# A change to a kernel

A Trainium2 kernel in Tile for eight cores. Each change is traced through the code before it is run; then its result is given, and at the end why.

## The inputs

From the reference program:

~~~python
kernel_name = 'mk_seq_postln_d1_jaxref_r8_b1ae79'
_drawn_inputs = setup_float32
def setup_float32(seed: int=0):
    np.random.seed(seed)
    _w = jnp.asarray
    def _L0_attn_setup():
        import jax, jax.numpy as jnp
        import numpy as np
        D_MODEL = 256
        N_HEAD = 16
        HEAD_DIM = D_MODEL // N_HEAD
        SCALE = 1.0 / HEAD_DIM ** 0.5
        key = jax.random.key(0)
        kx, kq, kk, kv, ko = jax.random.split(key, 5)
        std = 1.0 / np.sqrt(D_MODEL)
        return {'x': jax.random.normal(kx, (2, 256, D_MODEL), dtype=jnp.float32), 'w_q': jax.random.normal(kq, (D_MODEL, D_MODEL), dtype=jnp.float32) * std, 'w_k': jax.random.normal(kk, (D_MODEL, D_MODEL), dtype=jnp.float32) * std, 'w_v': jax.random.normal(kv, (D_MODEL, D_MODEL), dtype=jnp.float32) * std, 'w_o': jax.random.normal(ko, (D_MODEL, D_MODEL), dtype=jnp.float32) * std}
    _L0_attn_in = _L0_attn_setup()
    def _L0_ffn_setup():
        import math
        import jax, jax.numpy as jnp
        import numpy as np
        NUM_EXPERTS = 8
        TOP_K = 2
        CAP_FACTOR = 1.25
        D_MODEL = 256
        D_HIDDEN = 1024
        B, S = (4, 256)
        key = jax.random.key(0)
        ks = jax.random.split(key, 6)
        x = jax.random.normal(ks[0], (B, S, D_MODEL), dtype=jnp.float32)
        gating_w = jax.random.normal(ks[1], (D_MODEL, NUM_EXPERTS), dtype=jnp.float32) * (1.0 / math.sqrt(D_MODEL))
        w1 = jax.random.normal(ks[2], (NUM_EXPERTS, D_MODEL, D_HIDDEN), dtype=jnp.float32) * (1.0 / math.sqrt(D_MODEL))
        b1 = jnp.zeros((NUM_EXPERTS, D_HIDDEN), dtype=jnp.float32)
        w2 = jax.random.normal(ks[3], (NUM_EXPERTS, D_HIDDEN, D_MODEL), dtype=jnp.float32) * (1.0 / math.sqrt(D_HIDDEN))
        b2 = jnp.zeros((NUM_EXPERTS, D_MODEL), dtype=jnp.float32)
        return {'x': x, 'gating_w': gating_w, 'w1': w1, 'b1': b1, 'w2': w2, 'b2': b2}
    _L0_ffn_in = _L0_ffn_setup()
    _d = {'L0_attn_x': _L0_attn_in['x'], 'L0_attn_w_q': _L0_attn_in['w_q'], 'L0_attn_w_k': _L0_attn_in['w_k'], 'L0_attn_w_v': _L0_attn_in['w_v'], 'L0_attn_w_o': _L0_attn_in['w_o'], 'L0_ffn_gating_w': _L0_ffn_in['gating_w'], 'L0_ffn_w1': _L0_ffn_in['w1'], 'L0_ffn_b1': _L0_ffn_in['b1'], 'L0_ffn_w2': _L0_ffn_in['w2'], 'L0_ffn_b2': _L0_ffn_in['b2']}
    _x0 = _d['L0_attn_x']
    _d['L0_attn_x'] = jax.random.normal(jax.random.fold_in(jax.random.key(0), 1), (16, 256, 256), dtype=_x0.dtype)
    del _x0
    return _d
def setup_float32(seed=0):
    import zlib
    import numpy as np
    out = dict(_drawn_inputs(seed))
    spreads = {'L0_ffn_b1': (0.0, 0.1), 'L0_ffn_b2': (0.0, 0.1)}
    factors = {}
    for name, (base, spread) in spreads.items():
        noise = np.random.default_rng([zlib.crc32(name.encode()), seed]).standard_normal(out[name].shape)
        drawn = base * np.exp(spread * noise) if base else spread * noise
        out[name] = jnp.asarray(drawn.astype(out[name].dtype))
    for name, factor in factors.items():
        out[name] = (out[name] * factor).astype(out[name].dtype)
    return out
def setup_inputs():
    return {k: jnp.asarray(v).astype(jnp.bfloat16) for k, v in setup_float32(0).items()}
~~~

## The kernel

This version passes the check below.

~~~python
import concourse.bass as bass
import concourse.tile as tile
from concourse import mybir
from concourse.libnrt import PhysicalAddress, get_dma_mask_from_physical, logical_to_physical_core_id
BF = mybir.dt.bfloat16
F32 = mybir.dt.float32
I32 = mybir.dt.int32
ACTF = mybir.ActivationFunctionType
OP = mybir.AluOpType
AX = mybir.AxisListType
NE = 8
SB = 96
CAP = 1280.0
def input_shard_spec():
    return {"L0_attn_x": (("core_a", "core_b", "hbm"), None, None)}
def kernel(tc, ins, outs):
    nc = tc.nc
    x_d = ins["L0_attn_x"][:, :, :].flatten_outer_dims()
    wq_d, wk_d, wv_d, wo_d = (ins["L0_attn_w_" + c] for c in "qkvo")
    gw_d = ins["L0_ffn_gating_w"]
    w1_d, b1_d, w2_d, b2_d = (ins["L0_ffn_" + c] for c in ("w1", "b1", "w2", "b2"))
    out_d = outs[0][:, :, :].flatten_outer_dims()
    from contextlib import ExitStack
    ctx = ExitStack()
    with ctx:
        cp = ctx.enter_context(tc.tile_pool(name="const", bufs=1))
        rp = ctx.enter_context(tc.tile_pool(name="rot", bufs=2))
        att = ExitStack()
        pa = att.enter_context(tc.psum_pool(name="ps_a", bufs=1))
        pools = {}
        def ct(name, shape, dt=BF):
            return cp.tile(shape, dt, name=name)
        x_tok = ct("x_tok", [128, 4, 256])
        xr = x_d.rearrange("(t p) d -> p t d", p=128)
        w_nat = {c: ct("wn_" + c, [128, 2, 256]) for c in "qkvo"}
        def wload(eng, c, d):
            eng.dma_start(out=w_nat[c][:], in_=d.rearrange("(t p) d -> p t d", p=128))
        nc.sync.dma_start(out=x_tok[:, 0:2], in_=xr[:, 0:2])
        wload(nc.scalar, "q", wq_d)
        wload(nc.sync, "k", wk_d)
        wload(nc.scalar, "v", wv_d)
        nc.sync.dma_start(out=x_tok[:, 2:4], in_=xr[:, 2:4])
        wload(nc.sync, "o", wo_d)
        gw_s = ct("gw_s", [128, 2, NE])
        nc.sync.dma_start(out=gw_s[:], in_=gw_d.rearrange("(k p) e -> p k e", p=128))
        b1_n = ct("b1_n", [64, 128])
        nc.sync.dma_start(out=b1_n[:], in_=b1_d.rearrange("e (m p) -> (e m) p", p=128))
        b2_s = ct("b2_s", [NE, 256])
        nc.sync.dma_start(out=b2_s[:], in_=b2_d[:, :])
        w1_s = [ct(f"w1_{e}", [128, 2, 1024]) for e in range(NE)]
        w2_s = [ct(f"w2_{e}", [128, 8, 256]) for e in range(NE)]
        for h in range(2):
            for e in range(4 * h, 4 * h + 4):
                nc.sync.dma_start(out=w1_s[e][:], in_=w1_d[e].rearrange("(k p) h -> p k h", p=128))
            for e in range(4 * h, 4 * h + 4):
                nc.sync.dma_start(out=w2_s[e][:], in_=w2_d[e].rearrange("(k p) d -> p k d", p=128))
            if h == 0:
                b2sel = ct("b2sel", [128, 6, 256])
                for e in range(NE):
                    r = 64 * (e % 2)
                    nc.sync.dma_start(out=b2sel[r:r + 64, e // 2, :], in_=b2_d[e:e + 1, :].to_broadcast([64, 256]))
                    r = 32 * (e % 4)
                    nc.sync.dma_start(out=b2sel[r:r + 32, 4 + e // 4, :], in_=b2_d[e:e + 1, :].to_broadcast([32, 256]))
        nc.scalar.preload_act_table_set("natural_log_exp_and_others")
        ident = ct("ident", [128, 128])
        nc.gpsimd.memset(ident[:], 1.0)
        nc.gpsimd.affine_select(out=ident[:], in_=ident[:], compare_op=OP.is_equal, fill=0.0, base=0,
                                pattern=[[-1, 128]], channel_multiplier=1)
        pmask = ct("pmask", [128, 2], F32)
        ptmp = ct("ptmp", [128, 8, 16], F32)
        nc.gpsimd.memset(ptmp[:], 0.25)
        nc.gpsimd.affine_select(out=ptmp[:], in_=ptmp[:], compare_op=OP.is_equal, fill=0.0, base=0,
                                pattern=[[-16, 8], [-1, 16]], channel_multiplier=1)
        for par in range(2):
            nc.vector.tensor_reduce(pmask[:, par:par + 1], ptmp[:].rearrange("p (j a) c -> p a j c", a=2)[:, par],
                                    AX.XY, OP.add)
        v1 = ct("v1", [128, 4, 16, 17])
        nc.gpsimd.memset(v1[:], 1.0)
        ones = ct("ones", [128, 128])
        nc.vector.memset(ones[:], 1.0)
        mean_m = ct("mean_m", [128, 128])
        nc.vector.memset(mean_m[:], 1.0 / 256)
        upper = ct("upper", [128, 128])
        nc.gpsimd.memset(upper[:], 1.0)
        nc.gpsimd.affine_select(out=upper[:], in_=upper[:], compare_op=OP.is_gt, fill=0.0, base=0,
                                pattern=[[1, 128]], channel_multiplier=-1)
        iota1 = ct("iota1", [128, SB])
        nc.gpsimd.iota(iota1[:], pattern=[[1, SB]], base=1, channel_multiplier=0, allow_small_or_imprecise_dtypes=True)
        tri = ct("tri", [128, 16], F32)
        nc.vector.memset(tri[:, 0:8], 1.0)
        nc.vector.memset(tri[:, 8:16], 0.0)
        eps_t = ct("eps_t", [128, 1], F32)
        nc.vector.memset(eps_t[:], 1e-5)
        xT = ct("xT", [128, 2, 2, 256])
        wT = {c: ct("wT_" + c, [128, 2, 256]) for c in "vo"}
        wqk = ct("wqk", [128, 2, 2, 2, 128])
        kT = ct("kT", [128, 2, 2, 256])
        qz = ct("qz", [128, 2, 2, 2, 256])
        o_tok = ct("o_tok", [128, 2, 2, 2, 128])
        oT = ct("oT", [128, 2, 2, 256])
        gwh = ct("gwh", [128, 2, NE])
        gwl = ct("gwl", [128, 2, NE])
        gwc = ct("gwc", [128, 2, NE], F32)
        g2 = ct("g2", [128, 2, NE])
        b1T = ct("b1T", [128, 64], F32)
        x1 = ct("x1", [128, 4, 256])
        lraw = ct("lraw", [128, 4, NE], F32)
        srt = ct("srt", [128, 4, NE], F32)
        mask = ct("mask", [128, 4, NE], F32)
        mask_b = ct("mask_b", [128, 4, NE])
        pm = ct("pm", [128, 4, NE], F32)
        pmx = ct("pmx", [128, 2, NE, SB])
        pos_s = ct("pos_s", [128, 4, NE], F32)
        Pa = ct("Pa", [128, 4, NE, 64])
        Pb = ct("Pb", [128, 4, NE, 32])
        wsl = ct("wsl", [128, 2, 6], F32)
        sel = ct("sel", [128, 6, NE], F32)
        nc.gpsimd.memset(sel[:], 0.0)
        for n in range(4):
            for j in range(2):
                nc.gpsimd.memset(sel[64 * j:64 * j + 64, n, 2 * n + j:2 * n + j + 1], 1.0)
        for n in range(2):
            for j in range(4):
                nc.gpsimd.memset(sel[32 * j:32 * j + 32, 4 + n, 4 * n + j:4 * n + j + 1], 1.0)
        weff = ct("weff", [128, 4, NE], F32)
        weff_b = ct("weff_b", [128, 4, NE])
        wT_s = ct("wT_s", [NE, 512])
        cnt_mine = ct("cnt_mine", [128, 3, NE], F32)
        nc.vector.memset(cnt_mine[:], 0.0)
        rz_all = ct("rz_all", [128, 2, 2, 2, 8], F32)
        cnt_all = ct("cnt_all", [128, 8, 3, NE], F32)
        mv = ct("mv", [128, 4, 2], F32)
        rstd = ct("rstd", [128, 4], F32)
        st6 = ct("st6", [128, 4, 6], F32)
        busy = {"a": 0.0, "d": 0.0}
        def dve(c):
            busy["d"] = max(busy["d"], busy["a"] - 1000) + c
            busy["a"] = max(busy["a"], busy["d"] - 2500)
        def pick(ca, cd):
            e = "a" if busy["a"] + ca <= busy["d"] + cd else "d"
            busy[e] += ca if e == "a" else cd
            lag = busy[e] - 2500
            for k in busy:
                busy[k] = max(busy[k], lag)
            return e
        def evac(*pairs, n):
            e = pick(len(pairs) * (51 + n / 1.2), len(pairs) * (65 + n / 0.96))
            for out, in_ in pairs:
                (nc.scalar.copy if e == "a" else nc.vector.tensor_copy)(out, in_)
        def evac_scale(*trips, n):
            e = pick(len(trips) * (144 + n / 1.2), len(trips) * (125 + n / 1.92))
            for out, in_, scale in trips:
                if e == "a":
                    nc.scalar.activation(out, in_, ACTF.Copy, scale=scale)
                else:
                    nc.vector.tensor_scalar(out, in_, scale, None, OP.mult)
        def evac_relu(*trips, n):
            e = pick(len(trips) * (144 + n / 1.2), len(trips) * (125 + n / 0.96))
            for out, in_, bias in trips:
                if e == "a":
                    nc.scalar.activation(out, in_, ACTF.Relu, bias=bias)
                else:
                    nc.vector.tensor_scalar(out, in_, bias, 0.0, OP.add, OP.max)
        def mt(shape, dt=F32):
            if "f" in pools:
                return pools["f"].tile(shape, dt, name="m", tag="m", bufs=2)
            return pa.tile(shape, dt, name="sc", tag="sc", bufs=6)
        def x_transpose(b, eng):
            pt = mt([128, 2, 256], BF)
            for k in range(2):
                for t in range(2):
                    nc.tensor.transpose(pt[:, k, t * 128:(t + 1) * 128], x_tok[:, 2 * b + t, k * 128:(k + 1) * 128], ident[:])
            eng(xT[:, b], pt[:])
        def w_transpose(c, eng):
            pt = mt([128, 2, 256], BF)
            for k in range(2):
                for et in range(2):
                    nc.tensor.transpose(pt[:, k, et * 128:(et + 1) * 128], w_nat[c][:, et, k * 128:(k + 1) * 128], ident[:])
            eng(wT[c][:], pt[:])
        def qk_transpose(et, act):
            if act:
                for i, c, eng in ((1, "q", nc.scalar.copy), (0, "k", nc.vector.tensor_copy)):
                    pt = mt([128, 2, 128], BF)
                    for k in range(2):
                        nc.tensor.transpose(pt[:, k, :], w_nat[c][:, et, k * 128:(k + 1) * 128], ident[:])
                    eng(wqk[:, et, i], pt[:])
            else:
                pt = mt([128, 2, 2, 128], BF)
                for i, c in enumerate("kq"):
                    for k in range(2):
                        nc.tensor.transpose(pt[:, i, k, :], w_nat[c][:, et, k * 128:(k + 1) * 128], ident[:])
                nc.vector.tensor_copy(wqk[:, et], pt[:])
        def qkproj(b, et, act):
            if act:
                pk = mt([128, 256])
                pq = mt([128, 256])
                pk, pq = pk[:], pq[:]
            else:
                p = mt([128, 2, 256])
                pk, pq = p[:, 0, :], p[:, 1, :]
            for i, o in ((1, pq), (0, pk)) if act else ((0, pk), (1, pq)):
                for k in range(2):
                    nc.tensor.matmul(o, wqk[:, et, i, k, :], xT[:, b, k, :], start=(k == 0), stop=(k == 1))
            (nc.scalar.copy if act else nc.vector.tensor_copy)(kT[:, b, et, :], pk)
            for par in range(2):
                nc.vector.tensor_scalar(qz[:, b, et, par, :], pq, pmask[:, par:par + 1], None, OP.mult)
        def vproj(b):
            p = mt([128, 2, 256])
            for t in range(2):
                for k in range(2):
                    nc.tensor.matmul(p[:, t, :], xT[:, b, k, t * 128:(t + 1) * 128], wT["v"][:, k, :],
                                     start=(k == 0), stop=(k == 1))
            nc.vector.tensor_copy(v1[:, 2 * b:2 * b + 2, :, 0:16], p[:].rearrange("p t (h c) -> p t h c", c=16))
        groups = [(b, et, kt) for b in range(2) for et in range(2) for kt in range(2)]
        pTs, ops = {}, {}
        def warm(out, n, w):
            for _ in range(n):
                nc.tensor.matmul(out[:, 0:w * 128], ones[:], ones[:].unsqueeze(1).to_broadcast([128, w, 128]),
                                 start=True, stop=True, skip_group_check=True)
        def S(g):
            b, et, kt = groups[g]
            scs = [mt([128, 512]) for _ in range(4)]
            if g == 0:
                warm(scs[0], 1, 4)
            for j in range(4):
                r = slice(32 * j, 32 * j + 32)
                nc.tensor.matmul(scs[j][:], kT[r, b, et, kt * 128:(kt + 1) * 128],
                                 qz[r, b, et, :, :].rearrange("p a q -> p (a q)"), start=True, stop=True)
            for j in range(4):
                pT = rp.tile([128, 2, 256], BF, name="pT", tag="pT", bufs=8)
                nc.scalar.activation(pT[:].rearrange("p a q -> p (a q)"), scs[j][:], ACTF.Exp)
                pTs[g, j] = pT
        def PV(g, j):
            b, et, kt = groups[g]
            if kt == 0 and j == 0:
                ops[b, et] = pa.tile([128, 2, 8, 32], F32, name="o", tag="o", bufs=2)
            o = ops[b, et]
            for par in range(2):
                hl = 2 * j + par
                for qt in range(2):
                    nc.tensor.matmul(o[:, qt, hl, 0:17], pTs[g, j][:, par, qt * 128:(qt + 1) * 128],
                                     v1[:, 2 * b + kt, 8 * et + hl, :],
                                     start=(kt == 0 and j == 0 and par == 0 and qt == 0),
                                     stop=(kt == 1 and j == 3 and par == 1 and qt == 1), skip_group_check=True)
        def keep(g, n):
            o = ops[groups[g][:2]]
            for _ in range(n):
                nc.tensor.matmul(o[:, :, :, 17:32].rearrange("p t h c -> p (t h) c"), ones[:],
                                 ones[:, 0:15].unsqueeze(1).to_broadcast([128, 16, 15]), start=False, stop=False,
                                 skip_group_check=True)
        def o_norm(b, et):
            o = ops[b, et]
            rz = rz_all[:, b, et]
            nc.vector.reciprocal(rz, o[:, :, :, 16])
            nc.vector.tensor_tensor(o_tok[:, b, et].rearrange("p t (h c) -> p t h c", c=16), o[:, :, :, 0:16],
                                    rz.unsqueeze(3).to_broadcast([128, 2, 8, 16]), OP.mult)
        oTp = {}
        def o_transpose(b, et):
            if et == 0 or b:
                oTp[b] = mt([128, 2, 256], BF)
            pt = oTp[b][:, et]
            for t in range(2):
                nc.tensor.transpose(pt[:, t * 128:(t + 1) * 128], o_tok[:, b, et, t, :], ident[:])
            if b == 0:
                nc.vector.tensor_copy(oT[:, b, et, :], pt)
            else:
                evac((oT[:, b, et, :], pt), n=128)
        def gate_prep():
            p = mt([128, NE])
            for k in range(2):
                nc.tensor.matmul(p[:], mean_m[:], gw_s[:, k, :], start=(k == 0), stop=(k == 1))
            for k in range(2):
                nc.vector.tensor_sub(gwc[:, k, :], gw_s[:, k, :], p[:])
            nc.vector.tensor_copy(gwh[:], gwc[:])
            nc.vector.tensor_sub(gwl[:], gwc[:], gwh[:])
        def gate_prep2():
            p = mt([128, 2, NE])
            for ei in range(2):
                n = 0
                for eo in range(2):
                    for w in (gwh, gwl):
                        nc.tensor.matmul(p[:, ei, :], w_nat["o"][:, eo, ei * 128:(ei + 1) * 128], w[:, eo, :],
                                         start=(n == 0), stop=(n == 3))
                        n += 1
            nc.vector.tensor_copy(g2[:], p[:])
        def b1_transpose():
            pt = mt([128, 64], BF)
            nc.tensor.transpose(pt[:], b1_n[:], ident[0:64, 0:64])
            nc.vector.tensor_copy(b1T[:], pt[:])
        smalls = {}
        def gating(b):
            T = slice(2 * b, 2 * b + 2)
            smalls[b] = mt([128, 5, NE])
            p = smalls[b][:, 0:2]
            for t in range(2):
                tt = slice(t * 128, (t + 1) * 128)
                seq = [(xT[:, b, k, tt], w[:, k, :]) for k in range(2) for w in (gwh, gwl)]
                seq += [(oT[:, b, et, tt], g2[:, et, :]) for et in range(2)]
                for i, (l, r) in enumerate(seq):
                    nc.tensor.matmul(p[:, t, :], l, r, start=(i == 0), stop=(i == len(seq) - 1))
            nc.vector.tensor_copy(lraw[:, T], p)
            for t in range(2 * b, 2 * b + 2):
                nc.vector.max(srt[:, t, :], lraw[:, t, :])
            nc.vector.tensor_tensor(mask[:, T], lraw[:, T], srt[:, T, 1:2].to_broadcast([128, 2, NE]), OP.is_ge)
            nc.vector.tensor_copy(mask_b[:, T], mask[:, T])
        rps = {}
        def wo_resid(b, pool=None):
            if "f" not in pools:
                r = pa.tile([128, 2, 256], F32, name="o", tag="o", bufs=2)
            else:
                r = pool.tile([128, 2, 256], F32, name="z", tag="z") if pool else mt([128, 2, 256])
            rps[b] = r
            for t in range(2):
                nc.tensor.matmul(r[:, t, :], ident[:], x_tok[:, 2 * b + t, :], start=True, stop=False)
                for et in range(2):
                    nc.tensor.matmul(r[:, t, :], oT[:, b, et, t * 128:(t + 1) * 128], wT["o"][:, et, :],
                                     start=False, stop=(et == 1))
        def ln1(b):
            r = rps[b]
            T = slice(2 * b, 2 * b + 2)
            for t in range(2):
                nc.vector.bn_stats(st6[:, 2 * b + t, :], r[:, t, :])
                nc.vector.bn_aggr(mv[:, 2 * b + t, :], st6[:, 2 * b + t, :])
            nc.scalar.activation(rstd[:, T], mv[:, T, 1], ACTF.Ln, bias=eps_t[:])
            nc.scalar.activation(rstd[:, T], rstd[:, T], ACTF.Exp, scale=-0.5)
        def ln1_apply(b):
            r = rps[b]
            for t in range(2):
                nc.vector.tensor_scalar(x1[:, 2 * b + t, :], r[:, t, :], mv[:, 2 * b + t, 0:1],
                                        rstd[:, 2 * b + t:2 * b + t + 1], OP.subtract, OP.mult)
        def positions(b):
            T = slice(2 * b, 2 * b + 2)
            p = smalls[b][:, 2:5]
            nc.tensor.matmul(p[:, 0:2, :], upper[:], mask_b[:, T, :], start=True, stop=False, skip_group_check=True)
            nc.tensor.matmul(p[:, 1, :], ones[:], mask_b[:, 2 * b, :], start=False, stop=False, skip_group_check=True)
            for i in range(2):
                nc.tensor.matmul(p[:, 2, :], ones[:], mask_b[:, 2 * b + i, :], start=False, stop=(i == 1),
                                 skip_group_check=True)
            nc.vector.tensor_copy(pos_s[:, T], p[:, 0:2, :])
            nc.vector.tensor_copy(cnt_mine[:, b], p[:, 2, :])
            nc.vector.scalar_tensor_tensor(pm[:, T], pos_s[:, T], 1.0, mask[:, T], OP.add, OP.mult)
            for t in range(2 * b, 2 * b + 2):
                if t % 2:
                    nc.gpsimd.tensor_copy(pmx[:, t // 2], pm[:, t].unsqueeze(2).to_broadcast([128, NE, SB]))
            dve(400)
        def onehot(b, ts=(0, 1)):
            for t in (2 * b + i for i in ts):
                for P, lo, hi in ((Pa, 0, 64), (Pb, 64, SB)):
                    n = hi - lo
                    nc.vector.tensor_tensor(P[:, t, :, :], iota1[:, lo:hi].unsqueeze(1).to_broadcast([128, NE, n]),
                                            pmx[:, b, :, lo:hi] if t % 2 else
                                            pm[:, t, :].unsqueeze(2).to_broadcast([128, NE, n]), OP.is_equal)
            dve(750 * len(ts))
        dl = ct("dl", [128, 4, NE], F32)
        zs = ct("zs", [128, 4], F32)
        z2 = ct("z2", [128, 4], F32)
        def gate_weights(b):
            T = slice(2 * b, 2 * b + 2)
            nc.vector.tensor_tensor(dl[:, T], lraw[:, T], srt[:, T, 0:1].to_broadcast([128, 2, NE]), OP.subtract)
            nc.vector.tensor_mul(dl[:, T], dl[:, T], rstd[:, T].unsqueeze(2).to_broadcast([128, 2, NE]))
            nc.scalar.activation(dl[:, T], dl[:, T], ACTF.Exp)
            nc.vector.tensor_reduce(zs[:, T], dl[:, T], AX.X, OP.add)
            nc.vector.tensor_mul(weff[:, T], dl[:, T], mask[:, T])
            nc.vector.tensor_reduce(z2[:, T], weff[:, T], AX.X, OP.add)
            nc.vector.scalar_tensor_tensor(z2[:, T], zs[:, T], 1e-8, z2[:, T], OP.mult, OP.add)
            nc.vector.reciprocal(z2[:, T], z2[:, T])
            nc.vector.tensor_mul(weff[:, T], weff[:, T], z2[:, T].unsqueeze(2).to_broadcast([128, 2, NE]))
        def flags():
            rz = rz_all[:].rearrange("p b e t h -> p (b e t h)")
            t1 = ct("fl1", [128, 64], F32)
            okm = ct("okm", [128, 1])
            nc.vector.tensor_scalar(t1[:], rz, 1e-30, None, OP.is_gt)
            nc.vector.scalar_tensor_tensor(t1[:], rz, 1e25, t1[:], OP.is_lt, OP.mult)
            nc.vector.tensor_reduce(okm[:], t1[:], AX.X, OP.min)
            p = mt([128, 1])
            nc.tensor.matmul(p[:], ones[:], okm[:], start=True, stop=True)
            nc.vector.tensor_scalar(cnt_mine[:, 2, 0:1], p[:], 127.5, None, OP.is_lt)
            cm = ct("cm", [128, 1], F32)
            nc.vector.tensor_reduce(cm[:], cnt_mine[:, 0:2, :], AX.XY, OP.max)
            nc.vector.tensor_scalar(cnt_mine[:, 2, 1:2], cm[:], SB + 0.5, None, OP.is_gt)
        bad = ct("bad", [1, 1], I32)
        def exchange():
            with tc.collective(replica_groups=[list(range(8))], shared_outs=[cnt_all[:]], sems=1) as cc:
                (recv,) = cc.sems
                inc = cc.remote_dma_broadcast_einops(cnt_all[:].rearrange("p r b e -> p r (b e)"),
                                                     cnt_mine[:].rearrange("p b e -> p (b e)"),
                                                     remote_sem=recv, repeat="R p f -> S p R f")
                cc.wait_inc(recv, inc, acquire=[cnt_all[:]])
        lt = ct("lt", [128, 8], F32)
        off = ct("off", [128, 2, NE], F32)
        def offsets(first=True):
            if first:
                nc.vector.tensor_reduce(bad[:], cnt_all[0:1, :, 2, 0:2], AX.XY, OP.max)
                nc.vector.tensor_copy(lt[:], tri[:, bass.ds(8 - pid, 8)])
            call = rp.tile([128, 8, NE], F32, name="call", tag="call")
            nc.vector.tensor_add(call[:], cnt_all[:, :, 0, :], cnt_all[:, :, 1, :])
            nc.vector.tensor_mul(call[:], call[:], lt[:].unsqueeze(2).to_broadcast([128, 8, NE]))
            nc.vector.tensor_reduce(off[:, 0, :], call[:].rearrange("p r e -> p e r"), AX.X, OP.add)
            nc.vector.tensor_add(off[:, 1, :], off[:, 0, :], cnt_mine[:, 0, :])
        gpos = ct("gpos", [128, 4, NE], F32)
        def weighted(b):
            T = slice(2 * b, 2 * b + 2)
            nc.vector.tensor_tensor(gpos[:, T], pos_s[:, T], off[:, b, :].unsqueeze(1).to_broadcast([128, 2, NE]), OP.add)
            nc.vector.scalar_tensor_tensor(weff[:, T], gpos[:, T], CAP, weff[:, T], OP.is_lt, OP.mult)
            nc.vector.tensor_copy(weff_b[:, T], weff[:, T])
            dve(300)
        def slot_weights(b):
            p = mt([128, 6, NE])
            for n in range(6):
                for t in range(2 * b, 2 * b + 2):
                    nc.tensor.matmul(p[:, n, :], onehot_cols(t, n), weff_b[:, t, :], start=(n == 0 and t % 2 == 0),
                                     stop=(n == 5 and t % 2 == 1), skip_group_check=True)
            tmp = rp.tile([128, 6, NE], F32, name="wtmp", tag="wtmp")
            nc.vector.tensor_tensor(tmp[:], p[:], sel[:], OP.mult)
            nc.vector.tensor_reduce(wsl[:, b, :], tmp[:], AX.X, OP.add)
            dve(250)
        def weff_transpose(b):
            pt = mt([NE, 256], BF)
            for t in range(2):
                nc.tensor.transpose(pt[:, t * 128:(t + 1) * 128], weff_b[:, 2 * b + t, :], ident[:])
            evac((wT_s[:, b * 256:(b + 1) * 256], pt[:]), n=256)
        def onehot_cols(t, n):
            if n < 4:
                return Pa[:, t, 2 * n:2 * n + 2, :].rearrange("p e s -> p (e s)")
            return Pb[:, t, 4 * (n - 4):4 * (n - 4) + 4, :].rearrange("p e s -> p (e s)")
        xg = {}
        def gather(b, part, eng=None, pre=0):
            if b not in xg:
                xg[b] = rp.tile([128, NE, 2, SB], BF, name="xg", tag="xg", bufs=2)
            if part == 1:
                src, out = (lambda t: Pb[:, t, :, :]), xg[b][:, :, :, 64:SB]
            else:
                es = slice(2 * part, 2 * part + 4)
                src, out = (lambda t: Pa[:, t, es, :]), xg[b][:, es, :, 0:64]
            gp = mt([128, 2, 256])
            warm(gp[:].rearrange("p m n -> p (m n)"), pre, 4)
            for m in range(2):
                for t in range(2 * b, 2 * b + 2):
                    nc.tensor.matmul(gp[:, m, :], x1[:, t, m * 128:(m + 1) * 128], src(t).rearrange("p e s -> p (e s)"),
                                     start=(t % 2 == 0), stop=(t % 2 == 1))
            s_ = 32 if part == 1 else 64
            gv = gp[:].rearrange("p m (e s) -> p e m s", s=s_)
            if eng:
                eng(out, gv)
            else:
                evac((out, gv), n=512)
        pid = nc.vector.partition_id()
        tc_order = ctx.enter_context(tc.manual_schedule(engines={mybir.EngineType.PE}))
        wt = mt([128, 512])
        warm(wt, 23, 1)
        x_transpose(0, nc.vector.tensor_copy)
        warm(wt, 2, 1)
        qk_transpose(0, True)
        warm(wt, 6, 1)
        qkproj(0, 0, True)
        w_transpose("v", nc.vector.tensor_copy)
        x_transpose(1, nc.vector.tensor_copy)
        gate_prep()
        dve_order = tc.manual_schedule(engines={mybir.EngineType.DVE})
        fill = {
            (0, 0): [gate_prep2],
            (0, 1): [lambda: qkproj(1, 0, False)],
            (0, 2): [lambda: keep(0, 2)],
            (1, 0): [lambda: w_transpose("o", nc.vector.tensor_copy)],
            (1, 2): [lambda: vproj(1)],
            (1, 3): [lambda: o_norm(0, 0)],
            (2, 0): [lambda: qkproj(1, 1, False)],
            (2, 2): [lambda: keep(2, 1)],
            (3, 0): [lambda: o_transpose(0, 0)],
            (3, 1): [lambda: keep(3, 1)],
            (3, 2): [lambda: keep(3, 2)],
            (3, 3): [lambda: o_norm(0, 1)],
            (4, 0): [lambda: o_transpose(0, 1), lambda: keep(4, 1)],
            (4, 1): [lambda: keep(4, 1)],
            (4, 2): [dve_order.__enter__, lambda: gating(0), lambda: wo_resid(0), lambda: ln1(0)],
            (5, 1): [lambda: positions(0), lambda: onehot(0, (0,)), lambda: ln1_apply(0), lambda: onehot(0, (1,)),
                     lambda: dve_order.__exit__(None, None, None), lambda: keep(5, 4)],
            (5, 2): [lambda: keep(5, 3)],
            (5, 3): [lambda: o_norm(1, 0)],
            (6, 0): [b1_transpose, lambda: gate_weights(0)],
            (6, 1): [lambda: keep(6, 1)],
            (6, 2): [lambda: keep(6, 2)],
            (6, 3): [lambda: keep(6, 2), lambda: gather(0, 0, nc.vector.tensor_copy)],
            (7, 1): [lambda: gather(0, 1, nc.scalar.copy)],
            (7, 3): [lambda: o_norm(1, 1)],
        }
        S(0)
        qk_transpose(1, False)
        vproj(0)
        qkproj(0, 1, False)
        for g in range(8):
            if g + 1 < 8:
                S(g + 1)
            for j in range(4):
                PV(g, j)
                for f in fill.get((g, j), []):
                    f()
        att.close()
        pf = ctx.enter_context(tc.psum_pool(name="ps_f", bufs=1, reuse_waits="tile"))
        pools["f"] = pf
        hT, oa, pT_w = {}, {}, {}
        def layer1(b, e):
            for mq in range(2):
                hp = pf.tile([128, 4, 128], F32, name="h", tag="h", bufs=3)
                for i in range(4):
                    m = 4 * mq + i
                    for k in range(2):
                        nc.tensor.matmul(hp[:, i, 0:SB], w1_s[e][:, k, m * 128:(m + 1) * 128], xg[b][:, e, k, :],
                                         start=(k == 0), stop=(k == 1))
                ht = rp.tile([128, 4, SB], BF, name="hT", tag="hT", bufs=24)
                evac_relu(*[(ht[:, i, :], hp[:, i, 0:SB], b1T[:, e * 8 + 4 * mq + i:e * 8 + 4 * mq + i + 1]) for i in range(4)],
                          n=SB)
                hT[b, e, mq] = ht
        def layer2(b, n, es, s0, w):
            op = pf.tile([128, 256], F32, name="o", tag="o", bufs=2)
            for k in range(8):
                for j, e in enumerate(es):
                    nc.tensor.matmul(op[w * j:w * j + w, :], hT[b, e, k // 4][:, k % 4, s0:s0 + w], w2_s[e][:, k, :],
                                     start=(k == 0), stop=(k == 7), tile_position=(0, w * j))
            oa[b, n] = rp.tile([128, 256], BF, name="oa", tag="oa", bufs=8)
            nc.vector.tensor_tensor(oa[b, n][:], op[:], b2sel[:, n, :], OP.add)
            dve(330)
        def ptrans(b, n):
            pt = mt([128, 2, 2, 128], BF)
            for i in range(2):
                for t in range(2):
                    nc.tensor.transpose(pt[:, i, t, :], onehot_cols(2 * b + t, n + i), ident[:])
            tl = rp.tile([128, 2, 2, 128], BF, name="pTw", tag="pTw", bufs=6)
            evac_scale(*[(tl[:, i], pt[:, i], wsl[:, b, n + i:n + i + 1]) for i in range(2)], n=256)
            for i in range(2):
                pT_w[b, n + i] = tl[:, i]
        zt = {}
        def combine(b, tiles, first, last):
            if first and b == 0:
                z = pf.tile([128, 2, 256], F32, name="z", tag="z")
                zt[b] = [z[:, 0, :], z[:, 1, :]]
            elif first:
                zt[b] = [pf.tile([128, 256], F32, name=n, tag=n, bufs=k)[:] for n, k in (("z", 1), ("h", 3))]
            for t in range(2):
                z = zt[b][t]
                if first:
                    nc.tensor.matmul(z, ident[:], x1[:, 2 * b + t, :], start=(b == 1 or t == 0), stop=False,
                                     skip_group_check=True)
                for n in tiles:
                    nc.tensor.matmul(z, pT_w[b, n][:, t, :], oa[b, n][:], start=False,
                                     stop=(last and n == tiles[-1]), skip_group_check=True)
        y = ct("y", [128, 4, 256])
        st2 = ct("st2", [128, 4, 6], F32)
        mv2 = ct("mv2", [128, 4, 2], F32)
        rs2 = ct("rs2", [128, 4], F32)
        every = ct("every", [128, 4, 8, 256])
        nc.gpsimd.memset(every[:], 0.0)
        def ln2(b, z=None):
            z = z or zt[b]
            for t in range(2):
                g = 2 * b + t
                nc.vector.bn_stats(st2[:, g, :], z[t])
                nc.vector.bn_aggr(mv2[:, g, :], st2[:, g, :])
                nc.scalar.activation(rs2[:, g:g + 1], mv2[:, g, 1:2], ACTF.Ln, bias=eps_t[:])
                nc.scalar.activation(rs2[:, g:g + 1], rs2[:, g:g + 1], ACTF.Exp, scale=-0.5)
            for t in range(2):
                g = 2 * b + t
                nc.vector.tensor_scalar(y[:, g, :], z[t], mv2[:, g, 0:1], rs2[:, g:g + 1], OP.subtract, OP.mult)
        def send(b):
            with tc.collective(replica_groups=[list(range(8))], shared_outs=[every[:, 2 * b:2 * b + 2]], sems=2) as cc:
                for t in range(2):
                    inc = cc.remote_dma_broadcast_einops(every[:, 2 * b + t], y[:, 2 * b + t, :], remote_sem=cc.sems[t],
                                                         repeat="R p f -> S p R f")
                    cc.wait_inc(cc.sems[t], inc, acquire=[every[:, 2 * b + t]])
            write_out([(t, slice(0, 128), 0) for t in range(2 * b, 2 * b + 2)], [nc.sync])
        pieces = {0: [(0, slice(0, 128), 0), (1, slice(0, 128), 1)],
                  1: [(2 + h // 2, slice(64 * (h % 2), 64 * (h % 2) + 64), 2 + h) for h in range(4)]}
        def send_to_first(cc, b):
            for arm in tc.SwitchCoreId([mybir.EngineType.Pool], n=128):
                rank = arm.logical % 8
                chip = [logical_to_physical_core_id(arm.logical - rank + r, arm.node_id_4) for r in range(8)]
                masks = [get_dma_mask_from_physical(c, chip[0]) for c in chip]
                for t, ps, i in pieces[b] if rank else ():
                    cc.remote_dma(every[ps, t, rank, :], y[ps, t, :], remote_sem=cc.sems[i],
                                  pid=PhysicalAddress.from_phys(chip[0]).pnc, routing_id=arm.pa.rid,
                                  dma_engine_mask=masks[rank])
                if rank == 0:
                    cc.wait_entry_barrier(synchronizes=[every[:, 2 * b:2 * b + 2]])
                    for t, ps, i in pieces[b]:
                        cc.wait_inc(cc.sems[i], sum(bin(m).count("1") for m in masks[1:]), acquire=[every[ps, t]])
            for t in range(2 * b, 2 * b + 2):
                nc.sync.dma_start(out=out_v[t, :, 0], in_=y[:, t, :])
            write_out(pieces[b], [nc.sync, nc.scalar] if b else [nc.sync], 1)
        out_v = out_d.rearrange("(r t p) d -> t p r d", t=4, p=128)
        def write_out(parts, engs, first=0):
            for n, (t, ps, _) in enumerate(parts):
                engs[n % len(engs)].dma_start(out=out_v[t, ps, first:], in_=every[ps, t, first:])
        busy["a"] = 0.0
        busy["d"] = 1500.0
        PAIRS = [(0, (0, 1), 0, 64), (1, (2, 3), 0, 64), (2, (4, 5), 0, 64), (3, (6, 7), 0, 64)]
        Q = [(4, (0, 1, 2, 3), 64, 32), (5, (4, 5, 6, 7), 64, 32)]
        gather(0, 2)
        layer1(0, 0)
        o_transpose(1, 0)
        layer1(0, 1)
        o_transpose(1, 1)
        layer1(0, 2)
        gating(1)
        dve(600)
        layer2(0, *PAIRS[0])
        layer1(0, 3)
        wo_resid(1, pf)
        positions(1)
        flags()
        ln1(1)
        ln1_apply(1)
        dve(2200)
        layer1(0, 4)
        layer2(0, *PAIRS[1])
        onehot(1)
        exchange()
        gate_weights(1)
        dve(700)
        layer1(0, 5)
        layer2(0, *Q[0])
        layer1(0, 6)
        gather(1, 0)
        layer2(0, *PAIRS[2])
        gather(1, 1)
        layer1(0, 7)
        gather(1, 2)
        layer2(0, *PAIRS[3])
        layer1(1, 0)
        offsets()
        dve(500)
        weighted(0)
        layer2(0, *Q[1])
        layer1(1, 1)
        slot_weights(0)
        layer1(1, 2)
        ptrans(0, 0)
        layer2(1, *PAIRS[0])
        ptrans(0, 2)
        layer1(1, 3)
        ptrans(0, 4)
        layer2(1, *PAIRS[1])
        combine(0, (0, 1, 4, 2, 3, 5), True, True)
        layer1(1, 4)
        ln2(0)
        dve(1700)
        weighted(1)
        fast = ExitStack()
        cc = fast.enter_context(tc.collective(replica_groups=[list(range(8))], shared_outs=[every[:]], sems=7))
        passed = cc.remote_sem_update_broadcast(cc.sems[6]).ins
        cc.wait_inc(cc.sems[6], passed.remote_sem_inc(), acquire=[every[:]])
        send_to_first(cc, 0)
        layer2(1, *Q[0])
        layer1(1, 5)
        slot_weights(1)
        layer1(1, 6)
        ptrans(1, 0)
        layer2(1, *PAIRS[2])
        ptrans(1, 2)
        ptrans(1, 4)
        layer1(1, 7)
        combine(1, (0, 1, 4), True, False)
        layer2(1, *PAIRS[3])
        combine(1, (2,), False, False)
        layer2(1, *Q[1])
        combine(1, (3,), False, False)
        combine(1, (5,), False, True)
        with tc.manual_schedule(engines={mybir.EngineType.DVE, mybir.EngineType.Activation}):
            ln2(1)
        send_to_first(cc, 1)
        fast.close()
        def redo():
            for b in range(2):
                for et in range(2):
                    for qt in range(2):
                        for hl in range(8):
                            j, par = hl // 2, hl % 2
                            r = slice(32 * j, 32 * j + 32)
                            sp = mt([128, 256])
                            nc.tensor.matmul(sp[:], qz[r, b, et, par, qt * 128:(qt + 1) * 128], kT[r, b, et, :],
                                             start=True, stop=True)
                            m = rp.tile([128, 1], F32, name="fm", tag="fm")
                            z = rp.tile([128, 1], F32, name="fz", tag="fz")
                            nc.vector.tensor_reduce(m[:], sp[:], AX.X, OP.max)
                            nc.vector.tensor_scalar(m[:], m[:], -1.0, None, OP.mult)
                            pb = rp.tile([128, 256], BF, name="fp", tag="fp")
                            nc.scalar.activation(pb[:], sp[:], ACTF.Exp, bias=m[:])
                            pt = mt([128, 2, 128], BF)
                            for kt in range(2):
                                nc.tensor.transpose(pt[:, kt, :], pb[:, kt * 128:(kt + 1) * 128], ident[:])
                            pts = rp.tile([128, 2, 128], BF, name="fpt", tag="fpt")
                            nc.vector.tensor_copy(pts[:], pt[:])
                            o = mt([128, 17])
                            for kt in range(2):
                                nc.tensor.matmul(o[:], pts[:, kt, :], v1[:, 2 * b + kt, 8 * et + hl, :],
                                                 start=(kt == 0), stop=(kt == 1))
                            nc.vector.reciprocal(z[:], o[:, 16:17])
                            nc.vector.tensor_scalar(o_tok[:, b, et, qt, hl * 16:hl * 16 + 16], o[:, 0:16], z[:], None, OP.mult)
            for b in range(2):
                for et in range(2):
                    o_transpose(b, et)
                gating(b)
                positions(b)
                wo_resid(b)
                ln1(b)
                ln1_apply(b)
                gate_weights(b)
            exchange()
            offsets(first=False)
            x1T = rp.tile([128, 2, 4, 128], BF, name="x1T", tag="x1T", bufs=1)
            zacc = rp.tile([128, 4, 256], F32, name="zacc", tag="zacc", bufs=1)
            hD = rp.tile([128, 8, 512], BF, name="hD", tag="hD", bufs=1)
            for b in range(2):
                weighted(b)
                weff_transpose(b)
                for k in range(2):
                    pt = mt([128, 2, 128], BF)
                    for t in range(2):
                        nc.tensor.transpose(pt[:, t, :], x1[:, 2 * b + t, k * 128:(k + 1) * 128], ident[:])
                    nc.vector.tensor_copy(x1T[:, k, 2 * b:2 * b + 2, :], pt[:])
                for t in range(2 * b, 2 * b + 2):
                    p = mt([128, 256])
                    nc.tensor.matmul(p[:], ident[:], x1[:, t, :], start=True, stop=False)
                    nc.tensor.matmul(p[:], wT_s[:, t * 128:(t + 1) * 128], b2_s[:], start=False, stop=True)
                    nc.vector.tensor_copy(zacc[:, t, :], p[:])
            for e in range(NE):
                for m in range(8):
                    p = mt([128, 512])
                    for k in range(2):
                        nc.tensor.matmul(p[:], w1_s[e][:, k, m * 128:(m + 1) * 128], x1T[:, k].rearrange("p t n -> p (t n)"),
                                         start=(k == 0), stop=(k == 1))
                    nc.scalar.activation(hD[:, m, :], p[:], ACTF.Relu, bias=b1T[:, e * 8 + m:e * 8 + m + 1])
                for t in range(4):
                    p = mt([128, 256])
                    for k in range(8):
                        nc.tensor.matmul(p[:], hD[:, k, t * 128:(t + 1) * 128], w2_s[e][:, k, :], start=(k == 0), stop=(k == 7))
                    nc.vector.scalar_tensor_tensor(zacc[:, t, :], p[:], weff[:, t, e:e + 1], zacc[:, t, :], OP.mult, OP.add)
            for b in range(2):
                ln2(b, [zacc[:, 2 * b + t, :] for t in range(2)])
                send(b)
        rerun = nc.values_load(bad[0:1, 0:1], min_val=0, max_val=1)
        with tc.If(rerun != 0):
            redo()
~~~

## The check

Each version is built for the chip and then run in the instruction-level simulator with its race detector on. The run must end, and the outputs must be finite and agree with the reference within bounds. A version can fail by a data race, a semaphore race, a deadlock, NaN or inf, wrong values, a read of memory that it has not written, or a refusal by the build. The simulator fills memory that was never written with NaN and refuses most reads of bytes that still belong to an earlier tile. Tile gives a tile its slot at its first write; tiles of one tag take their slots in the order in which the code first writes them, while other ready work may be reordered; a deadlock over slots is found when the kernel is built.

## Change 1, to the kernel above

~~~diff
--- before.py
+++ after.py
@@ -476,12 +476,10 @@
             (5, 1): [lambda: positions(0), lambda: onehot(0, (0,)), lambda: ln1_apply(0), lambda: onehot(0, (1,)),
                      lambda: dve_order.__exit__(None, None, None), lambda: keep(5, 4)],
             (5, 2): [lambda: keep(5, 3)],
-            (5, 3): [lambda: o_norm(1, 0)],
-            (6, 0): [b1_transpose, lambda: gate_weights(0)],
-            (6, 1): [lambda: keep(6, 1)],
-            (6, 2): [lambda: keep(6, 2)],
-            (6, 3): [lambda: keep(6, 2), lambda: gather(0, 0, nc.vector.tensor_copy)],
-            (7, 1): [lambda: gather(0, 1, nc.scalar.copy)],
+            (6, 0): [lambda: gather(0, 0, nc.vector.tensor_copy)],
+            (6, 1): [lambda: gather(0, 1, nc.scalar.copy), b1_transpose],
+            (7, 0): [lambda: o_norm(1, 0)],
+            (7, 2): [lambda: keep(7, 1)],
             (7, 3): [lambda: o_norm(1, 1)],
         }
         S(0)
@@ -491,6 +489,8 @@
         for g in range(8):
             if g + 1 < 8:
                 S(g + 1)
+            if g == 6:
+                warm(mt([128, 512]), 5, 4)
             for j in range(4):
                 PV(g, j)
                 for f in fill.get((g, j), []):
@@ -614,8 +614,9 @@
         layer2(0, *PAIRS[1])
         onehot(1)
         exchange()
+        gate_weights(0)
         gate_weights(1)
-        dve(700)
+        dve(1400)
         layer1(0, 5)
         layer2(0, *Q[0])
         layer1(0, 6)
@@ -631,10 +632,10 @@
         weighted(0)
         layer2(0, *Q[1])
         layer1(1, 1)
+        layer1(1, 2)
         slot_weights(0)
-        layer1(1, 2)
+        layer2(1, *PAIRS[0])
         ptrans(0, 0)
-        layer2(1, *PAIRS[0])
         ptrans(0, 2)
         layer1(1, 3)
         ptrans(0, 4)
~~~

### Trace

1. The hunks in order.
- Fill table: `o_norm(1, 0)` moves from (5,3) to (7,0). `gate_weights(0)` leaves the table. `b1_transpose` moves to (6,1), `gather(0, 0)` from (6,3) to (6,0), `gather(0, 1)` from (7,1) to (6,1). The `keep(6, ...)` calls go and `keep(7, 1)` arrives at (7,2). Touched: tags `o` (2 banks), `sc` (6 banks), `xg`.
- Loop: at g == 6, `warm(mt([128, 512]), 5, 4)` takes one new `sc` tile.
- `gate_weights(0)` goes after `exchange()`, touching `dl`, `zs`, `z2`, `weff`, and `dve(700)` becomes `dve(1400)`.
- Tail: `layer1(1, 2)` before `slot_weights(0)`, and `layer2(1, *PAIRS[0])` before `ptrans(0, 0)`. Tags `hT` (24), `oa` (8), `pTw` (6), `m` (2), `h` (3), `o` (2).

2. Tag `o` in `pa`. First writes in code order are ops[0,0] at g=0, ops[0,1] at g=2, ops[1,0] at g=4, rps[0] at (4,2), ops[1,1] at g=6. Does ops[1,1] find a slot now that `o_norm(1, 0)` is traced later than `PV(6, 0)`? rps[0] has its last readers in `ln1_apply(0)` at (5,1), traced before g=6, so one bank frees there. Suppose instead that the slot of ops[1,0] were taken strictly in turn. `o_norm(1, 0)` needs only the PV matmuls of groups 4 and 5, all ahead of `PV(6, 0)` in PE order, and DVE is no longer in manual order since `dve_order.__exit__` at (5,1). Nothing it reads depends on group 6. Neither choice of slot gives a cycle.

3. Who writes ops[1,0] between (5,3) and the moved reader? `keep(g, n)` picks `ops[groups[g][:2]]`. For g=5 the calls sit at (5,1) and (5,2), before `PV(5, 3)`. `keep(7, 1)` selects ops[1,1], another tile. Columns 0:17 reach `o_norm(1, 0)` finished.

4. `keep(7, 1)` is now the first write to columns 17:32 of ops[1,1]. Does a matmul with `start=False` add to old bytes there? `PV(6, 0)` starts with `start=True` on par 0, qt 0, into 128 partitions. The Trainium skill's page on PSUM (Partial Sum Buffer) says that such a matmul clears the written bits of the whole 2 KiB bank on the quadrants written. Columns 17:32 have clear bits, so this matmul overwrites. Its columns never meet 0:17, which hold the partial sums, and no group opens a second `start=True` in that bank. `o_norm(1, 1)` reads only columns 0:16 and 16, and its position after `PV(7, 3)` is unchanged.

5. The warm tile. Shape [128,512] F32 is 2048 bytes, one bank; w=4 makes out[:, 0:512] with moving [128,4,128], 512 columns, legal for one matmul. `ones` was set by the DVE memset. Five writes by PE, each with `start=True`, never read. `wt` earlier is likewise written only, and its accessors are all on PE, so its release needs just those matmuls.

6. Does the `sc` pool deadlock with this extra tile? PE order near g=6: S(6), PV(5), S(7), warm, PV(6,0), gather(0,0), PV(6,1), gather(0,1), b1_transpose. S(7) takes four slots; S(6)'s four are freed by their exps, which write `pT` slots released by PV(4). S(7)'s exps need `pT` slots released by PV(5), already ahead in PE order. With 8 `pT` slots, groups 6 and 7 take 4 + 4. So the warm tile waits at most for S(6) exps. smalls[0], another `sc` tile, ends with the copies in `positions(0)` at (5,1), whose matmuls are earlier on PE. oTp[0] ended with the copy at (4,0). Every holder drains through work that precedes the waiter.

7. gather(0,0) at (6,0). Operands: `x1[:, 0:2]` from `ln1_apply(0)`, `Pa[:, t, 0:4, :]` from `onehot(0, (0,))` and `onehot(0, (1,))`, all traced at (5,1). Columns: 4·64 = 256 for each m, and gp is 2·256·4 = 2048 bytes. `gather(0, 1)` uses `Pb`, 8·32 = 256 columns, written in the same `onehot` calls. Their waits reach DVE and the Pool copy of `pmx`, neither needing later PE work. xg[0] is created once in part 0, and `gather(0, 2)` fills experts 4:8, columns 0:64, before `layer1(0, 4)`. Expert 0 uses parts 0 and 1, both before `layer1(0, 0)`.

8. `b1_transpose` writes `b1T` at (6,1); first reader is `evac_relu` in `layer1(0, 0)`, after the loop. Its [128,64] BF tile needs an `sc` slot, freed as in step 6. Closed.

9. `gate_weights(0)` after `exchange()`. Reads: lraw, srt, mask, rstd for T = 0:2. Were they overwritten meanwhile? `gating(1)` and `ln1(1)` write T = 2:4 only. Writes weff[:, 0:2]; the first reader is `weighted(0)`, after `offsets()`, traced later. `onehot(0)` reads `pm`, not weff. `exchange` sends `cnt_mine` only, which gate weights do not touch. Nothing reads uninitialised weff. The exp input is a DVE product in SBUF, and the table set holding Exp and Ln is unchanged.

10. `dve(1400)` changes only what `pick` chooses. Could a flipped choice be illegal? Each helper has an ACT and a DVE branch with PSUM source and SBUF destination; `evac_scale` uses a [128,1] scale on both, `evac_relu` a [128,1] bias on both. DVE inputs have one PSUM tensor each. Either branch gives the same function.

11. Tail swap: `hT`. layer1(0,0..7) writes 16 tiles, layer1(1,0..2) six more, 22 in all against 24, with batch 0's already being released by layer2(0). layer1(1,4) needs tiles 25 and 26, by when all batch 0 layer2 calls are earlier on PE. `layer2(1, *PAIRS[0])` reads hT[1,0] and hT[1,1], written before it.

12. `oa`: six of batch 0 plus PAIRS[0] and PAIRS[1] of batch 1 make eight before `combine(0)`; bound 8, met exactly, and the next, Q[0], follows combine(0). `pTw`: three tiles from ptrans(0,·), bound 6. `ptrans(0, 0)` reads `wsl` from `slot_weights(0)`, still earlier; `slot_weights(0)` reads weff_b from `weighted(0)`, still earlier. The `m` tile of slot_weights is released by its DVE multiply, independent of later PE work.

13. Pool handover. `att.close()` leaves ops[1,1] read by `o_norm(1, 1)` and the new warm tile, on its bank, with PE accessors only. A `pf` tile on that bank starts with PE writes, and the PE page says that MATMULs complete in program order. Batch-0 gather tiles are read by DVE or ACT, tracked accesses like the exps.

14. Forecast. No fault was met. The riskiest new access is ops[1,1]'s first write at `PV(6, 0)` while ops[1,0] is still unread; it is closed by `ln1_apply(0)` at (5,1) releasing rps[0], and by `o_norm(1, 0)` depending only on groups 4 and 5. The exact fit of `oa` at eight is next, closed by `combine(0, ...)`. The version is expected to pass.

Verdict before the run: it passes the check (chance of passing: 91 in 100).

### Result

The version passed the check.

## Why change 1 passed

A near version read memory that it had not written, or went out of bounds:

~~~text
concourse.bass_interp.WorkerFailure: Worker process crashed during simulation: 3 (exit code 1), 4 (exit code 1), 6 (exit code 1), 7 (exit code 1)
Worker 3 raised RuntimeError: Attempt to read data for sbuf tensor weff_237 (id: 66) accessed memory that's uninitialized
(The other workers' errors are in this exception's `raised`, and on stderr.)
~~~

From that version to this one:

~~~diff
--- before.py
+++ after.py
@@ -615,6 +615,7 @@
         onehot(1)
         exchange()
+        gate_weights(0)
         gate_weights(1)
-        dve(700)
+        dve(1400)
         layer1(0, 5)
         layer2(0, *Q[0])
@@ -632,8 +633,8 @@
         layer2(0, *Q[1])
         layer1(1, 1)
+        layer1(1, 2)
         slot_weights(0)
-        layer1(1, 2)
+        layer2(1, *PAIRS[0])
         ptrans(0, 0)
-        layer2(1, *PAIRS[0])
         ptrans(0, 2)
         layer1(1, 3)
~~~

The easiest place to break was `weff[:, 0:2]`. The change takes `gate_weights(0)` out of the fill table, where `nc.vector.tensor_mul(weff[:, T], dl[:, T], mask[:, T])` filled that half before anything read it. On the main path its first reader is `weighted(0)`, through `nc.vector.scalar_tensor_tensor(weff[:, T], gpos[:, T], CAP, weff[:, T], OP.is_lt, OP.mult)`, where `weff` is both an input and the output. The added `gate_weights(0)` after `exchange()` comes before `offsets()` and `weighted(0)` in the code, so the write exists and the read depends on it.

The near version lacked that line; it also had `dve(700)` and the older order of four calls in the tail, none of which writes `weff`. Outside `redo()` only `gate_weights(1)` remained, which fills columns 2:4. Its run stopped with `sbuf tensor weff_237` "accessed memory that's uninitialized". The message names the tensor and not the instruction; by the code, the only read of `weff` on the main path without an earlier write is the one in `weighted(0)`. The rule that decides it comes from the message and the stated check: a DVE read such as this one needs an earlier write of the same slice of the same tile.

The late call finds its inputs intact. `gating(1)` and `ln1(1)` write only the slice 2:4 of `lraw`, `srt`, `mask` and `rstd`. `dve(1400)` only steers `pick`, and the two swaps, `layer1(1, 2)` with `slot_weights(0)` and `layer2(1, *PAIRS[0])` with `ptrans(0, 0)`, leave `weff` alone.

The trace in hindsight. The forecast was right. Step 9 decided it: it named the first reader of `weff[:, 0:2]`, `weighted(0)`, and checked that batch 1 does not overwrite the inputs. Step 14 ranks the first write of ops[1,1] as the riskiest access, while the near run shows that the sharper edge was the write of `weff`, which step 9 had already closed. Step 2 rested on the allocator's slot choice, which is not printed, and argued both ways. The pass settles that the moved `o_norm(1, 0)`, the extra `sc` tile and the exact fit of eight `oa` tiles give no slot deadlock. Behaviour on a chip: not run.

To carry over. When a change takes a producer call such as `gate_weights(0)` out of a schedule table, find its new call site on the main path and check that it precedes the first reader of the same slice, here `weff[:, 0:2]` in `weighted(0)`. A call for the other batch, or one inside the conditional `redo()`, does not fill it.
